# A change to a kernel

A Trainium2 kernel in raw Bass. Each change is traced through the code before it is run; then its result is given, and at the end why.

## The inputs

From the reference program:

~~~python
kernel_name = 'mk_vit_tower_postln_d1_tok_img768_r4_d61e68'
~~~

The reference program's inputs, by name, type and shape:

~~~text
x: float32 [64, 224, 224, 3]
L0_tok_W: float32 [192, 768]
L0_tok_b: float32 [192]
L0_tok_cls_token: float32 [1, 1, 192]
L0_tok_pos_embed: float32 [1, 197, 192]
L0_attn_w_in: float32 [768, 192]
L0_attn_w_conv: float32 [384, 1, 4]
L0_attn_w_xproj: float32 [33, 384]
L0_attn_w_dt: float32 [384, 1]
L0_attn_b_dt: float32 [384]
L0_attn_a_log: float32 [384, 16]
L0_attn_d_param: float32 [384]
L0_attn_w_out: float32 [192, 384]
L0_ffn_W_qkv: float32 [576, 192]
L0_ffn_b_qkv: float32 [576]
L0_ffn_W_gate: float32 [8, 192]
L0_ffn_b_gate: float32 [8]
L0_ffn_A: float32 [8, 16, 192]
L0_ffn_B_lora: float32 [8, 576, 16]
L0_ffn_W_proj: float32 [192, 192]
L0_ffn_b_proj: float32 [192]
~~~

## The kernel

This version passes the check below. Parts that the changes do not touch are left out, as marked.

~~~python
import concourse.bass as bass
from concourse import mybir
from contextlib import ExitStack
NB, SIDE, PATCH, CH = 64, 14, 16, 3
EMB, DIN, NST, NTAP = 192, 384, 16, 4
NEXP, RANK, ALPHA = 8, 16, 32
HEADS, HD = 12, 16
LTOK = SIDE * SIDE + 1
NPATCH = SIDE * SIDE
G = 2
NPAIR = NB // G
T = G * LTOK
TP = G * NPATCH
KP = CH * PATCH * PATCH // 128
DC = DIN // 128
ROWS = (LTOK + 1) // 2
NTILE = 2 * G
HSLOT = 32
HPC = 128 // HSLOT
HC = HEADS // HPC
QPC = 6
QC = HEADS // QPC
MROW = QPC * HD
PADW = 256
SCALE = float(HD) ** -0.5
EPS = 1e-5
LN_EXP_TABLES, SILU_TABLES = 6, 18
class Pair:
    def __init__(self, j, off):
        self.j, self.off = j, off
    def plus(self, d):
        return Pair(self.j, self.off + d)
    @property
    def parity(self):
        return self.off % 2
    def has(self, d):
        return self.j is not None or self.off + d >= 0
    @property
    def exists(self):
        return self.j is not None or 0 <= self.off < NPAIR
    def times(self, k, c):
        v = self.off * k + c
        return v if self.j is None else self.j * (2 * k) + v
class Order:
    def __init__(self, names):
        self.names = list(names)
        self.at = {n: k for k, n in enumerate(self.names)}
        assert len(self.at) == len(self.names)
        self.n = 0
    def step(self, name):
        assert self.names[self.n % len(self.names)] == name, (name, self.names[self.n % len(self.names)])
        self.n += 1
        return 1
    def count(self, pair, name):
        return pair.times(len(self.names), self.at[name] + 1)
def tower_kernel(nc, x, w_patch, pos, cls, b_patch, w_in, w_conv, w_proj_bc, w_proj_dt, w_dt, b_dt,
                 a_log, d_param, w_out, w_qk, w_v, w_gate, w_down, w_o, res0, res1, resb,
                 ident, swap, sel, kmask, vmask, rev, out):
    fp32, bf16 = mybir.dt.float32, mybir.dt.bfloat16
    ALU = mybir.AluOpType
    ACT = mybir.ActivationFunctionType
    AX = mybir.AxisListType
    ctx = ExitStack()
    with ctx:
        def sb(name, shape, dt=fp32):
            return ctx.enter_context(nc.sbuf_tensor(name, shape, dt))
        def sem(name):
            return ctx.enter_context(nc.semaphore(name))
        wpatch_sb = sb("wpatch_sb", [128, KP, EMB])
        pos_sb = [sb("pos0_sb", [128, LTOK]), sb("pos1_sb", [64, LTOK])]
        cls_sb = sb("cls_sb", [128, 2])
        bp_sb = sb("bp_sb", [128, 2])
        win_sb = sb("win_sb", [128, 2, 2 * DIN])
        conv_sb = sb("conv_sb", [128, DC, NTAP])
        wbc_sb = sb("wbc_sb", [128, DC, 96])
        wraw_sb = sb("wraw_sb", [128, DC, 1])
        wdt_sb = sb("wdt_sb", [128, DC])
        bdt_sb = sb("bdt_sb", [128, DC])
        negA = sb("negA", [128, DC, NST])
        d_sb = sb("d_sb", [128, DC])
        wout_sb = sb("wout_sb", [128, DC, EMB])
        wqk_sb = sb("wqk_sb", [128, 3, 2 * QC * 128])
        wv_sb = sb("wv_sb", [128, 3, EMB])
        wgate_sb = sb("wgate_sb", [128, 2, NEXP])
        wdown_sb = sb("wdown_sb", [128, 2, 128])
        wo_sb = sb("wo_sb", [128, HC, EMB])
        res0_sb = sb("res0_sb", [128, EMB])
        res1_sb = sb("res1_sb", [128, EMB])
        resb_sb = sb("resb_sb", [128, EMB])
        id_sb = sb("id_sb", [128, 128])
        swap_sb = sb("swap_sb", [128, 128])
        sel_sb = sb("sel_sb", [96, 2 * NST, 128], bf16)
        kmask_sb = sb("kmask_sb", [128, QPC])
        vmask_sb = sb("vmask_sb", [ROWS, 1])
        rev_sb = sb("rev_sb", [ROWS, NTILE, NEXP])
        xin = sb("xin", [128, KP, TP])
        hT = [[sb(f"hT{m}_{b}", [128, G, LTOK]) for m in range(2)] for b in range(2)]
        xpad = sb("xpad", [128, DC, G, LTOK + 3])
        cv = sb("cv", [128, DC, T])
        ex = sb("ex", [128, DC, T])
        xs = [sb(f"xs{b}", [128, DC, T]) for b in range(2)]
        sz = [sb(f"sz{b}", [128, DC, T]) for b in range(2)]
        dt = [sb(f"dt{b}", [128, DC, T]) for b in range(2)]
        dtx = [sb(f"dtx{b}", [128, DC, T]) for b in range(2)]
        bc = [sb(f"bc{b}", [96, T], bf16) for b in range(2)]
        bcrest = sb("bcrest", [64, T])
        NA, NU = 2, 4
        abar = [sb(f"abar{k}", [128, DC, G, LTOK]) for k in range(NA)]
        state = [sb(f"state{k}", [128, DC, T]) for k in range(NU)]
        b_sb = sb("b_sb", [128, 1, T])
        yacc = sb("yacc", [128, DC, T])
        y = sb("y", [128, DC, T])
        st = [sb(f"st{k}", [ROWS, NTILE, 6]) for k in range(2)]
        mv = [sb(f"mv{k}", [ROWS, NTILE, 2]) for k in range(2)]
        rs = [sb(f"rs{k}", [ROWS, NTILE]) for k in range(2)]
        shift = [sb(f"shift{k}", [ROWS, NTILE]) for k in range(2)]
        h1 = sb("h1", [ROWS, NTILE, PADW])
        h1T = [sb(f"h1T{m}", [128, T]) for m in range(2)]
        gk = [sb(f"gk{k}", [ROWS, NTILE, NEXP]) for k in range(5)]
        gs = sb("gs", [ROWS, NTILE])
        ad = sb("ad", [128, T])
        aw = sb("aw", [128, T])
        km = sb("km", [128, HEADS, T])
        q = sb("q", [128, QC, T])
        va = sb("va", [ROWS, NTILE, HEADS, HSLOT])
        mpad = sb("mpad", [ROWS, NTILE, QC * 128])
        pT = [sb(f"pT{k}", [ROWS, 2, HPC, LTOK]) for k in range(2)]
        wrank = pT[0][:].rearrange("p k h t -> p (k h t)")[:, 0:NTILE * 128]
        o = sb("o", [128, HC, T])
        rinv = km[:, 0:HC, :]
        fin = pT[1][:].rearrange("p k h t -> p (k h t)")[:, 0:NTILE * EMB].rearrange("p (t e) -> p t e", e=EMB)
        eps_sb = sb("eps_sb", [ROWS, 1])
        square_sb = sb("square_sb", [128, 1])
        PS = ctx.enter_context(nc.psum_tensor("PS", [128, 8, 512], fp32))
        BB, CB, AB, FB = 0, 2, 4, 7
        NBC, NAB = 2, 3
        s_load = sem("s_load")
        s_cast = sem("s_cast")
        s_setup = sem("s_setup")
        s_setup2 = sem("s_setup2")
        s_x = sem("s_x")
        s_apart = sem("s_apart")
        s_out = sem("s_out")
        steps = range(NST)
        POOL_TERMS = (2, 4, 6, 8)
        front_pe = sem("front_pe")
        f_pe = Order(["patch0", "patch1"] + [f"xz{m}" for m in range(6)] + ["raw", "bc"])
        front_act = sem("front_act")
        f_act = Order([f"xz{m}" for m in range(6)] + ["xs", "sz"]
                      + [f"abs{c}" for c in range(DC)] + [f"relu{c}" for c in range(DC)] + ["ep", "square", "lp"])
        SMALL = 2.0 ** -6
        front_dve = sem("front_dve")
        f_dve = Order(["hT0", "hT1"] + [f"conv{c}{j}" for c in range(DC) for j in range(NTAP)]
                      + [f"split{k}" for k in range(5)] + ["chosen"])
        front_pool = sem("front_pool")
        f_pool = Order(["series", "small", "large", "dt", "dtx"])
        b_broadcast = sem("b_broadcast")
        b_done = Order(steps)
        c_broadcast = sem("c_broadcast")
        c_done = Order(steps)
        state_summed = sem("state_summed")
        n_done = Order(steps)
        skip_term = sem("skip_term")
        k_done = Order(range(DC))
        input_term = sem("input_term")
        u_done = Order([n for n in steps if n not in POOL_TERMS])
        b_copied = sem("b_copied")
        bc_done = Order(POOL_TERMS)
        pool_term = sem("pool_term")
        pu_done = Order(POOL_TERMS)
        scanned = sem("scanned")
        h_done = Order(steps)
        c_applied = sem("c_applied")
        hc_done = Order(steps)
        decayed = sem("decayed")
        a_done = Order(steps)
        groups = [(g, j) for g in range(G) for j in range(HC)]
        smax = [(g, qt, hp) for g in range(G) for qt in range(2) for hp in range(HEADS // 2)]
        uses = [("out0", "a", "norm1"), ("out1", "a", "norm3"), ("proj0", "z", "fin1"), ("proj1", "z", "fin3"),
                ("h1T0", "a", "h1T0"), ("h1T1", "a", "h1T1"),
                ("gate", "d", "gd"), ("down", "a", "down"), ("spread", "d", "aw"),
                ("v0", "a", "v1"), ("v1", "a", "v3")]
        for j in range(QC):
            uses += [(f"k{j}", "a", f"k{j}{QPC - 1}"), (f"q{j}", "a", f"q{j}")]
        uses += [(f"s{k}", "d", f"max{k}") for k in range(len(smax))]
        uses += [(f"m{j}", "d", f"qm{j}") for j in range(QC)]
        seq = []
        for k in range(len(groups) + 1):
            if k < len(groups):
                seq += [("t", k, kt, hp) for kt in range(2) for hp in range(2)]
            if k >= 1:
                seq += [("pv", k - 1)]
        for s in seq:
            uses.append(("t%d%d%d" % s[1:], "a", "e%d%d%d" % s[1:]) if s[0] == "t" else (f"pv{s[1]}", "a", f"o{s[1]}"))
        uses += [(f"r{j}", "a", f"lr{j}") for j in range(HC)]
        turn = {u[0]: k for k, u in enumerate(uses)}
        gated = sem("gated")
        z_done = Order(["yz"])
        attn_pe = sem("attn_pe")
        a_pe = Order([u[0] for u in uses if u[1] != "z"])
        end_pe = sem("end_pe")
        z_pe = Order(["proj0", "proj1"])
        end_act = sem("end_act")
        z_act = Order(["ln2", "ln3"] + [f"fin{t}" for t in range(NTILE)])
        end_pool = sem("end_pool")
        z_pool = Order(["on"])
        end_dve = sem("end_dve")
        z_dve = Order([f"ft{t}" for t in range(NTILE)] + [f"fv{t}" for t in range(NTILE)] + ["shift"])
        attn_act = sem("attn_act")
        a_act = Order(["ln0", "ln1"] + [f"norm{t}" for t in range(NTILE)] + ["h1T0", "h1T1", "ge", "down"]
                      + [f"v{t}" for t in range(NTILE)]
                      + [n for j in range(QC) for n in [f"k{j}{i}" for i in range(QPC)] + [f"q{j}"]]
                      + [("e%d%d%d" % s[1:]) if s[0] == "t" else f"o{s[1]}" for s in seq]
                      + [f"lr{j}" for j in range(HC)] + ["er"])
        attn_dve = sem("attn_dve")
        a_dve = Order([f"st{t}" for t in range(NTILE)] + [f"mv{t}" for t in range(NTILE)]
                      + ["shift", "gmx", "gd", "gs", "gr", "gp"]
                      + [f"{a}0" for a in ("gm", "ge", "gc", "gt", "go")] + ["gx"]
                      + [f"{a}1" for a in ("gm", "ge", "gc", "gt", "go")] + ["gu", "gw", "gwr", "aw"]
                      + [f"max{k}" for k in range(len(smax))] + [f"qm{j}" for j in range(QC)])
        def apart(engine):
            engine.sem_inc(s_apart, 1)
        def bank(name):
            return AB + turn[name] % NAB
        def last_read(p, name):
            for d in (0, -1, -2):
                for i in reversed(range(turn[name] if d == 0 else len(uses))):
                    _, who, what = uses[i]
                    owner = p.plus(d - 1 if who == "z" else d)
                    if i % NAB != turn[name] % NAB or not owner.exists:
                        continue
                    if who == "z":
                        return end_act, z_act.count(owner, what)
                    if who == "a":
                        return attn_act, a_act.count(owner, what)
                    return attn_dve, a_dve.count(owner, what)
            return attn_dve, None
        def term_read(p, n):
            if n in POOL_TERMS:
                return pool_term, pu_done.count(p, n)
            return input_term, u_done.count(p, n)
        def b_read(p, n):
            if n in POOL_TERMS:
                return b_copied, bc_done.count(p, n)
            return input_term, u_done.count(p, n)
        def cols(tile):
            g, qt = tile // 2, tile % 2
            a = g * LTOK + qt * (LTOK - ROWS)
            return slice(a, a + ROWS)
        def flat(t):
            return t[:, :, :].rearrange("p c t -> p (c t)")
        def tok(h):
            return h[:, :, :].rearrange("p g t -> p (g t)")
        score_plan = [f"s{k}" for k in range(len(smax))]
        value_plan = [("t%d%d%d" % s[1:]) if s[0] == "t" else f"pv{s[1]}" for s in seq]
        FRONT = {"patch", "xz", "conv", "silu", "raw", "series", "bc", "log", "large", "chosen"}
        TAIL = {"on", "proj", "fin"}
        pe_plan = {0: ["patch0", "out0", "out1"], 1: ["proj"], 2: ["patch1", "h1T"], 3: ["gate", "xz0"],
                   4: ["spread", "v", "k0", "q0", "xz1"], 5: ["k1", "q1", "xz2", "xz3"],
                   6: score_plan[:3] + ["xz4"] + score_plan[3:6] + ["xz5"], 7: score_plan[6:14],
                   8: ["raw"] + score_plan[14:22],
                   9: score_plan[22:] + ["m", "bc"] + value_plan[:2],
                   10: value_plan[2:8], 11: value_plan[8:14], 12: value_plan[14:20], 13: value_plan[20:26],
                   14: value_plan[26:], 15: ["r"]}
        act_plan = {1: ["norm"], 2: ["fin"], 3: ["h1T", "gate"], 4: ["xz0", "v", "k0", "q0", "xz1"],
                    5: ["k1", "q1", "xz2", "xz3"], 6: ["xz4", "xz5"], 7: ["silu"],
                    8: ["raw"], 9: value_plan[:2], 10: ["log"] + value_plan[2:8], 11: value_plan[8:14], 12: value_plan[14:20],
                    13: value_plan[20:26], 14: value_plan[26:], 15: ["r"]}
        dve_plan = {0.6: ["yz"], 1.6: ["norm", "patch0"], 2.3: ["fin"], 2.6: ["patch1"], 3.3: ["gate"], 3.6: ["aw"],
                    4.6: ["conv0"],
                    5.6: ["conv1", "conv2"], 6.3: score_plan[:3], 6.6: score_plan[3:6],
                    7: score_plan[6:9], 7.3: score_plan[9:12], 7.6: score_plan[12:15],
                    8: score_plan[15:18], 8.3: score_plan[18:21], 8.6: score_plan[21:24],
                    9.3: ["m"], 10.3: ["bc"], 12.6: ["chosen"]}
        pool_plan = {0: ["on"], 9: ["series"], 10: ["large"], 13: ["chosen"]}
        def works(plan, n, f, a, z):
            for w in plan.get(n, []):
                p = z if w in TAIL else f if w.rstrip("0123456789") in FRONT else a
                if p:
                    yield w, p
        def program(engine, loop, part):
            def it(j, i, f=True, s=True, a=True, z=True):
                part(Pair(j, i + 1) if f else None, Pair(j, i) if s else None,
                     Pair(j, i - 1) if a else None, Pair(j, i - 2) if z else None)
            it(None, -1, s=False, a=False, z=False)
            it(None, 0, a=False, z=False)
            it(None, 1, z=False)
            it(None, 2)
            with engine.Fori(1, (NPAIR - 2) // 2) as j:
                it(j, 1)
                it(j, 2)
            it(None, NPAIR - 1, f=False)
            it(None, NPAIR, f=False, s=False)
            it(None, NPAIR + 1, f=False, s=False, a=False)
        NLOADS = 31
        block = ctx.enter_context(nc.Block())
        @block.sync
        def _(sp):
            loads = [(wpatch_sb[:], w_patch), (pos_sb[0][:], pos[0:128, :]), (pos_sb[1][:], pos[128:EMB, :]),
                     (cls_sb[:], cls), (bp_sb[:], b_patch), (win_sb[:], w_in), (conv_sb[:], w_conv),
                     (wbc_sb[:], w_proj_bc), (wraw_sb[:], w_proj_dt), (wdt_sb[:], w_dt), (bdt_sb[:], b_dt),
                     (negA[:], a_log), (d_sb[:], d_param), (wout_sb[:], w_out), (wqk_sb[:], w_qk),
                     (wv_sb[:], w_v), (wgate_sb[:], w_gate), (wdown_sb[:], w_down), (wo_sb[:], w_o),
                     (res0_sb[:], res0), (res1_sb[:], res1), (resb_sb[:], resb), (id_sb[:], ident),
                     (swap_sb[:], swap), (kmask_sb[:], kmask), (vmask_sb[:], vmask), (rev_sb[:], rev),
                     (state[0][0:96, :, :].rearrange("p c t -> p (c t)")[:, 0:1024], sel[:, 0:1024]),
                     (state[1][0:96, :, :].rearrange("p c t -> p (c t)")[:, 0:1024], sel[:, 1024:2048]),
                     (state[2][0:96, :, :].rearrange("p c t -> p (c t)")[:, 0:1024], sel[:, 2048:3072]),
                     (state[3][0:96, :, :].rearrange("p c t -> p (c t)")[:, 0:1024], sel[:, 3072:4096])]
            assert len(loads) == NLOADS
            for dst, src in loads:
                sp.dma_start(dst, src).then_inc(s_load, 16)
            def part(f, s, a, z):
                if f:
                    if f.has(-1):
                        sp.wait_ge(front_pe, f_pe.count(f.plus(-1), "patch1"))
                    src = x[f.off] if f.j is None else x[f.j * 2 + f.off]
                    sp.dma_start(xin[:], src).then_inc(s_x, 16)
                if z:
                    sp.wait_ge(end_act, z_act.count(z, "fin3"))
                    dst = out[z.off] if z.j is None else out[z.j * 2 + z.off]
                    sp.dma_start(dst[:, 0:ROWS, :].rearrange("g t e -> t g e"),
                                 fin[:, 0:NTILE:2, :]).then_inc(s_out, 16)
                    sp.dma_start(dst[:, ROWS:LTOK, :].rearrange("g t e -> t g e"),
                                 fin[1:ROWS, 1:NTILE:2, :]).then_inc(s_out, 16)
            program(sp, None, part)
            sp.wait_ge(s_out, 32 * NPAIR)
        @block.gpsimd
        def _(pool):
            pool.wait_ge(s_setup2, 2)
            def add_state(p, n):
                if n == 0:
                    pool.wait_ge(skip_term, k_done.count(p, DC - 1))
                else:
                    pool.wait_ge(state_summed, n_done.count(p, n - 1))
                pool.wait_ge(c_applied, hc_done.count(p, n))
                nc.gpsimd.tensor_tensor(flat(yacc), flat(yacc), flat(state[n % NU]),
                                        ALU.add).then_inc(state_summed, n_done.step(n))
            def term(p, n):
                pool.wait_ge(b_copied, bc_done.count(p, n))
                if n >= NU:
                    pool.wait_ge(state_summed, n_done.count(p, n - NU))
                elif p.has(-1):
                    pool.wait_ge(state_summed, n_done.count(p.plus(-1), NST + n - NU))
                nc.gpsimd.tensor_tensor(state[n % NU][:], dtx[p.parity][:], b_sb[:].to_broadcast([128, DC, T]),
                                        ALU.mult).then_inc(pool_term, pu_done.step(n))
            def end(z, what):
                pool.wait_ge(attn_act, a_act.count(z, "er"))
                nc.gpsimd.tensor_tensor(flat(o), flat(o), flat(rinv), ALU.mult).then_inc(end_pool, z_pool.step("on"))
            def front(f, what):
                b = f.parity
                if what == "large":
                    pool.wait_ge(front_act, f_act.count(f, "lp"))
                    apart(pool)
                    nc.gpsimd.tensor_scalar(flat(ex), flat(ex), -SMALL, 0.0, ALU.add,
                                            ALU.max).then_inc(front_pool, f_pool.step("large"))
                if what == "series":
                    pool.wait_ge(front_act, f_act.count(f, "square"))
                    apart(pool)
                    nc.gpsimd.tensor_scalar(flat(dtx[b]), flat(dtx[b]), 1.0 / 3, 1.0 - 9.0 / 48, ALU.mult,
                                            ALU.add).then_inc(front_pool, f_pool.step("series"))
                    pool.wait_ge(front_pool, f_pool.count(f, "series"))
                    if f.has(-2):
                        pool.wait_ge(decayed, a_done.count(f.plus(-2), NST - 1))
                    nc.gpsimd.tensor_tensor(flat(dt[b]), flat(dtx[b]), flat(ex),
                                            ALU.mult).then_inc(front_pool, f_pool.step("small"))
                if what == "chosen":
                    pool.wait_ge(front_dve, f_dve.count(f, "chosen"))
                    nc.gpsimd.tensor_tensor(flat(dt[b]), flat(dt[b]), flat(cv),
                                            ALU.add).then_inc(front_pool, f_pool.step("dt"))
                    pool.wait_ge(front_pool, f_pool.count(f, "dt"))
                    nc.gpsimd.tensor_tensor(flat(dtx[b]), flat(dt[b]), flat(xs[b]),
                                            ALU.mult).then_inc(front_pool, f_pool.step("dtx"))
            def part(f, s, a, z):
                for n in steps:
                    if s and n + 1 in POOL_TERMS:
                        term(s, n + 1)
                    if s and n >= 1:
                        add_state(s, n - 1)
                    for w, p in works(pool_plan, n, f, a, z):
                        (front if p is f else end)(p, w)
                if s:
                    add_state(s, NST - 1)
            program(pool, None, part)
        @block.scalar
        def _(act):
            act.wait_ge(s_load, 16 * NLOADS)
            def tables(number):
                nc.scalar.add_instruction(mybir.InstLoadActFuncSet(
                    name=nc.get_next_instruction_name(), engine=mybir.EngineType.Activation,
                    act_func_set_id=number, ins=[], outs=[]))
            tables(LN_EXP_TABLES)
            nc.scalar.activation(negA[:], negA[:], ACT.Exp).then_inc(s_cast, 1)
            def decay(p, n):
                if n == 0:
                    act.wait_ge(front_pool, f_pool.count(p, "dt"))
                if n >= NA:
                    act.wait_ge(scanned, h_done.count(p, n - NA))
                else:
                    if p.has(-1):
                        act.wait_ge(scanned, h_done.count(p.plus(-1), NST + n - NA))
                b = p.parity
                for c in range(DC):
                    last = nc.scalar.activation(
                        abar[n % NA][:, c, :, 1:], dt[b][:, c, :].rearrange("p (g t) -> p g t", g=G)[:, :, 1:],
                        ACT.Exp, scale=negA[:, c, n:n + 1])
                last.then_inc(decayed, a_done.step(n))
            def copy_b(p, n):
                act.wait_ge(b_broadcast, b_done.count(p, n))
                k = POOL_TERMS.index(n)
                if k:
                    act.wait_ge(pool_term, pu_done.count(p, POOL_TERMS[k - 1]))
                elif p.has(-1):
                    act.wait_ge(pool_term, pu_done.count(p.plus(-1), POOL_TERMS[-1]))
                nc.scalar.activation(b_sb[:, 0, :], PS[:, BB + n % NBC, 0:T],
                                     ACT.Copy).then_inc(b_copied, bc_done.step(n))
            def skip(p):
                if p.has(-1):
                    act.wait_ge(gated, z_done.count(p.plus(-1), "yz"))
                for c in range(DC):
                    nc.scalar.activation(yacc[:, c, :], xs[p.parity][:, c, :], ACT.Copy,
                                         scale=d_sb[:, c:c + 1]).then_inc(skip_term, k_done.step(c))
            def front(f, what):
                fbank = PS[:, FB, 0:T]
                if what[:2] == "xz":
                    m = int(what[2])
                    act.wait_ge(front_pe, f_pe.count(f, what))
                    if m < DC:
                        if f.has(-1):
                            act.wait_ge(front_dve, f_dve.count(f.plus(-1), f"conv{DC - 1}{NTAP - 1}"))
                        nc.scalar.activation(xpad[:, m, :, 3:], fbank.rearrange("p (g t) -> p g t", g=G),
                                                        ACT.Copy).then_inc(front_act, f_act.step(what))
                    else:
                        if f.has(-2):
                            act.wait_ge(gated, z_done.count(f.plus(-2), "yz"))
                        nc.scalar.activation(sz[f.parity][:, m - DC, :], fbank, ACT.Copy).then_inc(front_act, f_act.step(what))
                if what == "silu":
                    b = f.parity
                    tables(SILU_TABLES)
                    act.wait_ge(front_dve, f_dve.count(f, f"conv{DC - 1}{NTAP - 1}"))
                    if f.has(-2):
                        act.wait_ge(skip_term, k_done.count(f.plus(-2), DC - 1))
                    act.wait_ge(front_act, f_act.count(f, "xz5"))
                    nc.scalar.activation(flat(xs[b]), flat(cv), ACT.Silu).then_inc(front_act, f_act.step("xs"))
                    nc.scalar.activation(flat(sz[b]), flat(sz[b]), ACT.Silu).then_inc(front_act, f_act.step("sz"))
                    tables(LN_EXP_TABLES)
                if what == "raw":
                    act.wait_ge(front_pe, f_pe.count(f, "raw"))
                    act.wait_ge(front_act, f_act.count(f, "xs"))
                    if f.has(-1):
                        act.wait_ge(front_pool, f_pool.count(f.plus(-1), "dtx"))
                    for c in range(DC):
                        nc.scalar.activation(ex[:, c, :], fbank, ACT.Abs, scale=wdt_sb[:, c:c + 1],
                                                        bias=bdt_sb[:, c:c + 1]).then_inc(front_act, f_act.step(f"abs{c}"))
                    for c in range(DC):
                        nc.scalar.activation(cv[:, c, :], fbank, ACT.Relu, scale=wdt_sb[:, c:c + 1],
                                                        bias=bdt_sb[:, c:c + 1]).then_inc(front_act, f_act.step(f"relu{c}"))
                    act.wait_ge(front_act, f_act.count(f, f"abs{DC - 1}"))
                    nc.scalar.activation(flat(ex), flat(ex), ACT.Exp, scale=-1.0).then_inc(front_act, f_act.step("ep"))
                    act.wait_ge(front_act, f_act.count(f, "ep"))
                    if f.has(-2):
                        act.wait_ge(pool_term, pu_done.count(f.plus(-2), POOL_TERMS[-1]))
                        act.wait_ge(input_term, u_done.count(f.plus(-2), NST - 1))
                    nc.scalar.activation(flat(dtx[f.parity]), flat(ex), ACT.Square,
                                         bias=square_sb[:]).then_inc(front_act, f_act.step("square"))
                if what == "log":
                    act.wait_ge(front_pool, f_pool.count(f, "small"))
                    nc.scalar.activation(flat(dtx[f.parity]), flat(ex), ACT.Ln, bias=1.0).then_inc(front_act, f_act.step("lp"))
            def attn(a, what):
                if what == "norm":
                    act.wait_ge(attn_dve, a_dve.count(a, f"mv{NTILE - 1}"))
                    nc.scalar.activation(rs[0][:], mv[0][:, :, 1], ACT.Ln, bias=eps_sb[:]).then_inc(attn_act, a_act.step("ln0"))
                    act.wait_ge(attn_act, a_act.count(a, "ln0"))
                    nc.scalar.activation(rs[0][:], rs[0][:], ACT.Exp, scale=-0.5).then_inc(attn_act, a_act.step("ln1"))
                    if a.has(-1):
# ... lines 476 to 552 left out
            def part(f, s, a, z):
                if s:
                    decay(s, 0)
                for n in steps:
                    if s and n + 1 in POOL_TERMS:
                        copy_b(s, n + 1)
                    if s and n + 1 < NST:
                        decay(s, n + 1)
                    if s and n == 1:
                        skip(s)
                    for w, p in works(act_plan, n, f, a, z):
                        (front if p is f else attn)(p, w)
            program(act, None, part)
        @block.vector
        def _(dve):
            TT, TS, STT = nc.vector.tensor_tensor, nc.vector.tensor_scalar, nc.vector.scalar_tensor_tensor
# ... lines 569 to 595 left out
            def term(p, n):
                if n == 0:
                    dve.wait_ge(front_pool, f_pool.count(p, "dtx"))
                dve.wait_ge(b_broadcast, b_done.count(p, n))
                if n >= NU:
                    dve.wait_ge(state_summed, n_done.count(p, n - NU))
                else:
                    if p.has(-1):
                        dve.wait_ge(state_summed, n_done.count(p.plus(-1), NST + n - NU))
                bb = PS[:, BB + n % NBC:BB + n % NBC + 1, 0:T].to_broadcast([128, DC, T])
                TT(state[n % NU][:], dtx[p.parity][:], bb, ALU.mult).then_inc(input_term, u_done.step(n))
            def times_c(p, n):
                dve.wait_ge(c_broadcast, c_done.count(p, n))
                dve.wait_ge(scanned, h_done.count(p, n))
                cb = PS[:, CB + n % NBC:CB + n % NBC + 1, 0:T].to_broadcast([128, DC, T])
                TT(state[n % NU][:], state[n % NU][:], cb, ALU.mult).then_inc(c_applied, hc_done.step(n))
            def scan(p, n):
                dve.wait_ge(decayed, a_done.count(p, n))
                term_done, count = term_read(p, n)
                dve.wait_ge(term_done, count)
                nc.vector.tensor_tensor_scan(
                    flat(state[n % NU]), abar[n % NA][:].rearrange("p c g t -> p (c g t)"), flat(state[n % NU]),
                    0.0, ALU.mult, ALU.add).then_inc(scanned, h_done.step(n))
            def front(f, what):
# ... lines 620 to 641 left out
                if what == "bc":
# ... lines 643 to 652 left out
                    nc.vector.tensor_copy(bc[b][0:32, :], bcrest[0:32, :]).then_inc(front_dve, f_dve.step("split4"))
                if what == "chosen":
                    dve.wait_ge(front_pool, f_pool.count(f, "large"))
                    apart(dve)
                    nc.vector.copy_predicated(flat(dt[b]), flat(ex).bitcast(mybir.dt.uint32), flat(dtx[b])).then_inc(front_dve, f_dve.step("chosen"))
            def attn(a, what):
                b = a.parity
                V = nc.vector
# ... lines 661 to 686 left out
                    def wide(v):
                        return v[:].rearrange("p (t o) -> p t o", o=1).to_broadcast([ROWS, NTILE, NEXP])
# ... lines 689 to 741 left out
            def part(f, s, a, z):
                if s:
                    term(s, 0)
                for n in steps:
                    if s and n + 1 < NST and n + 1 not in POOL_TERMS:
                        term(s, n + 1)
                    for w, p in works(dve_plan, n, f, a, z):
# ... lines 749 to 761 left out
        def _(pe):
            MM = nc.tensor.matmul
            pe.wait_ge(s_setup2, 2)
            pe.wait_ge(s_setup, 2)
            def b_row(p, n):
                if n == 0:
                    pe.wait_ge(front_dve, f_dve.count(p, "split4"))
                if n >= NBC:
                    reader, count = b_read(p, n - NBC)
                    pe.wait_ge(reader, count)
                elif p.has(-1):
                    reader, count = b_read(p.plus(-1), NST + n - NBC)
                    pe.wait_ge(reader, count)
                MM(PS[:, BB + n % NBC, 0:T], sel_sb[:, n, :], bc[p.parity][:],
                   start=True, stop=True).then_inc(b_broadcast, b_done.step(n))
            def c_row(p, n):
                if n >= NBC:
                    pe.wait_ge(c_applied, hc_done.count(p, n - NBC))
                elif p.has(-1):
                    pe.wait_ge(c_applied, hc_done.count(p.plus(-1), NST + n - NBC))
                MM(PS[:, CB + n % NBC, 0:T], sel_sb[:, NST + n, :], bc[p.parity][:],
                   start=True, stop=True).then_inc(c_broadcast, c_done.step(n))
            def front(f, what):
# ... lines 785 to 798 left out
                if what[:2] == "xz":
# ... lines 800 to 805 left out
                    MM(PS[:, FB, 0:T], win_sb[0:65, 1, 128 * m:128 * m + 128], tok(hT[b][1])[0:65, :],
                                 start=False, stop=True).then_inc(front_pe, f_pe.step(what))
                if what in ("raw", "bc"):
                    pe.wait_ge(front_act, f_act.count(f, "xs" if what == "raw" else f"relu{DC - 1}"))
                    rows = 128 if what == "raw" else 96
                    for c in range(DC):
                        w = wraw_sb[:, c, :].to_broadcast([128, 128]) if what == "raw" else wbc_sb[:, c, :]
                        last = MM(PS[0:rows, FB, 0:T], w, xs[b][:, c, :], start=(c == 0), stop=(c == DC - 1))
                    last.then_inc(front_pe, f_pe.step(what))
            def attn(a, what):
# ... lines 816 to 828 left out
                if what == "proj":
                    for k in range(2):
                        reader, count = last_read(a.plus(1), f"proj{k}")
                        if count is not None:
                            pe.wait_ge(reader, count)
                        pe.wait_ge(end_pool, z_pool.count(a, "on"))
                        for t in (2 * k, 2 * k + 1):
                            dst = PS[0:ROWS, bank(f"proj{k}"), (t % 2) * EMB:(t % 2 + 1) * EMB]
# ... lines 837 to 952 left out
            def part(f, s, a, z):
                if s:
                    b_row(s, 0)
                    b_row(s, 1)
                for n in steps:
                    if s:
                        if n + 2 < NST:
                            b_row(s, n + 2)
                        c_row(s, n)
                    for w, p in works(pe_plan, n, f, a, z):
                        (front if p is f else attn)(p, w)
            program(pe, None, part)
_NAMES = ["x", "w_patch", "pos", "cls", "b_patch", "w_in", "w_conv", "w_proj_bc", "w_proj_dt", "w_dt", "b_dt",
# ... lines 966 to 969 left out
    def chunks(w, bias=None):
        k, n = w.shape
        kc = -(-k // 128)
        a = np.zeros((kc * 128, n), np.float32)
        a[:k] = w
        if bias is not None:
            a[k] = bias
        return np.ascontiguousarray(a.reshape(kc, 128, n).transpose(1, 0, 2))
# ... lines 978 to 997 left out
    def slots(w):
        a = np.zeros((w.shape[0], 2 * QC, 128), np.float32)
        a[:, :, :MROW] = w[:, :2 * EMB].reshape(w.shape[0], 2 * QC, MROW)
        return a
# ... lines 1002 to 1033 left out
def kernel(**inputs):
# ... lines 1035 to 1041 left out
    for name, a in laid.items():
        arrays[f"in_{name}_dram"] = a
        args.append(nc.dram_tensor(f"in_{name}_dram", a.shape, _mybir.dt.from_np(a.dtype), kind="ExternalInput").ap())
    args.append(nc.dram_tensor("out_0_dram", (NPAIR, G, LTOK, EMB), _mybir.dt.float32, kind="ExternalOutput").ap())
# ... lines 1046 to 1049 left out
~~~

## The check

Each version is built for the chip and then run in the instruction-level simulator with its race detector on. The run must end, and the outputs must be finite and agree with the reference within bounds. A version can fail by a data race, a semaphore race, a deadlock, NaN or inf, wrong values, a read of memory that it has not written, or a refusal by the build. The simulator fills memory that was never written with NaN and refuses most reads of bytes that still belong to an earlier tile.

## Change 1, to the kernel above

~~~diff
--- before.py
+++ after.py
@@ -142,7 +142,7 @@
         s_apart = sem("s_apart")
         s_out = sem("s_out")
         steps = range(NST)
-        POOL_TERMS = (2, 4, 6, 8)
+        POOL_TERMS = (1, 3, 5, 7, 9)
         front_pe = sem("front_pe")
         f_pe = Order(["patch0", "patch1"] + [f"xz{m}" for m in range(6)] + ["raw", "bc"])
         front_act = sem("front_act")
@@ -264,7 +264,7 @@
                    14: value_plan[26:], 15: ["r"]}
         act_plan = {1: ["norm"], 2: ["fin"], 3: ["h1T", "gate"], 4: ["xz0", "v", "k0", "q0", "xz1"],
                     5: ["k1", "q1", "xz2", "xz3"], 6: ["xz4", "xz5"], 7: ["silu"],
-                    8: ["raw"], 9: value_plan[:2], 10: ["log"] + value_plan[2:8], 11: value_plan[8:14], 12: value_plan[14:20],
+                    8: ["raw"], 9: value_plan[:2], 10: value_plan[2:8] + ["log"], 11: value_plan[8:14], 12: value_plan[14:20],
                     13: value_plan[20:26], 14: value_plan[26:], 15: ["r"]}
         dve_plan = {0.6: ["yz"], 1.6: ["norm", "patch0"], 2.3: ["fin"], 2.6: ["patch1"], 3.3: ["gate"], 3.6: ["aw"],
                     4.6: ["conv0"],
@@ -272,7 +272,7 @@
                     7: score_plan[6:9], 7.3: score_plan[9:12], 7.6: score_plan[12:15],
                     8: score_plan[15:18], 8.3: score_plan[18:21], 8.6: score_plan[21:24],
                     9.3: ["m"], 10.3: ["bc"], 12.6: ["chosen"]}
-        pool_plan = {0: ["on"], 9: ["series"], 10: ["large"], 13: ["chosen"]}
+        pool_plan = {0: ["on"], 9: ["series"], 11: ["large"], 13: ["chosen"]}
         def works(plan, n, f, a, z):
             for w in plan.get(n, []):
                 p = z if w in TAIL else f if w.rstrip("0123456789") in FRONT else a
~~~

### Trace

1. The hunks in order.
 - `POOL_TERMS` goes from `(2, 4, 6, 8)` to `(1, 3, 5, 7, 9)`. It touches `b_sb`, `state[1]` and `state[3]`, bank BB+1, and the counts of `b_copied`, `pool_term` and `input_term`.
 - `act_plan` slot 10: `"log"` moves behind `value_plan[2:8]`. It touches `ex`, `dtx[f.parity]` and `front_act` "lp".
 - `pool_plan`: `"large"` moves from slot 10 to slot 11. It touches `ex` and `front_pool` "large".

2. Counts. `bc_done` and `pu_done` now have 5 names per pair. `u_done` has 11: 0, 2, 4, 6, 8, 10 to 15. ACT's slots 0, 2, 4, 6, 8 call `copy_b` for 1, 3, 5, 7, 9, and Pool's `term` calls match. DVE issues term(0), then 2, 4, 6, 8, 10 to 15. Each `Order.step` assertion holds, and term 15 remains a DVE term, so `u_done.count(..., NST - 1)` exists.

3. Bank reuse with NBC = 2. b_row(3) writes BB+1 after `b_read(p, 1)`, which is b_copied, count 1 in pair 0. b_row(2) writes BB+0 after input_term(0). For the next pair b_row(0) and b_row(1) wait on input_term 14 and 15. ACT reads BB+1 only, while DVE's even terms read BB+0. Closed by `pe.wait_ge(reader, count)`.

4. `b_sb`: copy_b(3) waits pool_term(1), copy_b(9) waits pool_term(7), and copy_b(1) of pair p waits pool_term of 9 in p-1. Single buffer, every overwrite ordered.

5. `state` slots: Pool term(5) writes state[1] after `state_summed` of term 1. Term(9) waits for 5. The scan waits `term_read`, which gives pool_term for odd n up to 9. Could Pool block itself? term(n+1) in slot n needs state_summed(n-3), issued in slot n-2. No cycle.

6. Who orders the read of `dtx` in Pool's first term? `term` waits only `b_copied` and, with a previous pair, `state_summed`. In the old version the first Pool term was 2: b_copied(2) needs b_broadcast(2), b_row(2) waits input_term(0), and DVE's term(0) has `dve.wait_ge(front_pool, f_pool.count(p, "dtx"))`. That chain carried the dtx completion.

7. The same chain for n = 1, pair 0. `it(None, -1)` ends Pool's front with the "dtx" multiply in slot 13, which writes `dtx[0]`; s is None, so no add_state follows it. `it(None, 0)` starts with Pool's `term(s, 1)`, which reads `dtx[0]`. `p.has(-1)` is 0 - 1 >= 0, false, so state_summed is not waited on. Only b_copied >= 1 remains. copy_b(1) waits b_broadcast(1). b_row(1) has no reader wait in pair 0; b_row(0) before it waits front_dve "split4", from slot 10.3, before "chosen". ACT's decay(s, 0) before copy_b waits front_pool "dt", one short of "dtx". DVE's term(0), the waiter on "dtx", is not in this chain. No semaphore path reaches from the dtx write to the read.

8. Does the Pool queue itself close it? The write and the read are consecutive Pool instructions. The Trainium skill (GPSIMD Engine Reference) says each core starts the next instruction when its own share is finished and that completion does not hold back the next one; its measured stale case is a read of another core's partitions, and here the partitions match. That makes silicon staleness uncertain. However, this kernel waits for its own Pool results everywhere else: `pool.wait_ge(front_pool, f_pool.count(f, "dt"))` before reading dt on the same lanes, likewise "series" before "small", and state_summed(n-1) before yacc. The Bass rules also say same-engine waits are often required. The read in step 7 is the one without a wait, so a detector working from semaphores has nothing to order it.

9. Later pairs: term(1) waits `state_summed` of (p-1, 13), whose add_state is queued after the dtx multiply. With FIFO per core, its completion implies dtx's. So pair 0 is the bare case.

10. The move of log: ACT runs value work, then Ln into `dtx` from `ex` after "small". Pool's "large" rewrites `ex` after "lp". DVE's "chosen" at 12.6 waits "large", reached after add_state(10), which needs times_c(10). DVE's slot body is partly left out, but slot 10's C product does not depend on the slot 12 work in any printed line. PE's value matmuls in slot 10 need b_row(12), hence input_term(10), and c_row(10), hence c_applied(8). No wait on "lp" or "large" among them, so no cycle is seen.

11. Weighing. Hunks two and three close. The first hunk loses the transitive dtx ordering because the first Pool term precedes the first bank reuse. The unordered pair is met at the start of pair 0's scan, on every schedule. Values would probably be right in program order, so the forecast is a data race report on `dtx0`, the doubt being whether same-engine Pool order is credited.

Verdict before the run: it fails with a data race (chance of passing: 14 in 100).

### Result

The version failed with a data race.

~~~text
RaceCondition: Single-core race (core 0)
READ(dtx0) without proper synchronization with prior op WRITE(dtx0) which is Pool instruction #10, but this READ is only synchronized with Pool instructions through #9.
Prior Instruction I-176 :  PL TensorTensor wait:S[front_pool]>=4 out=[dt.float32@dtx0_set:[[1182, 128], [1, 1182]]] in=[dt.float32@dt0_set:[[1182, 128], [1, 1182]], dt.float32@xs0_set:[[1182, 128], [1, 1182]]] op=AluOpType.mult  update:S[front_pool]++1
Current Instruction I-178 :  PL TensorTensor wait:S[b_copied]>=1 out=[dt.float32@state1_set:[[1182, 128], [1, 1182]]] in=[dt.float32@dtx0_set:[[1182, 128], [1, 1182]], dt.float32@b_sb_set:[[394, 128], [0, 3], [1, 394]]] op=AluOpType.mult  update:S[pool_term]++1
~~~

## Trying a fix

Step 7 found it: I-176, Pool instruction #10, is the "dtx" multiply into `dtx0`; I-178 is `term(s, 1)`, whose sole wait `b_copied>=1` covers Pool only through #9. The repair must supply the missing `front_pool` "dtx" wait at the first Pool term.

~~~diff
--- before.py
+++ after.py
@@ -338,4 +338,6 @@
                                         ALU.add).then_inc(state_summed, n_done.step(n))
             def term(p, n):
+                if n == POOL_TERMS[0]:
+                    pool.wait_ge(front_pool, f_pool.count(p, "dtx"))
                 pool.wait_ge(b_copied, bc_done.count(p, n))
                 if n >= NU:
~~~

The wait counts the "dtx" multiply before term 1 reads `dtx`, and Pool's later terms follow it. That multiply is queued one iteration earlier, so the wait cannot block on itself, and every later `front_pool` increment follows the wait in Pool's queue. No semaphore or count is added. The remaining risk is a second fault behind the first, from the moved `"log"` and `"large"` or from left-out lines; a pass is expected. Chance of passing: 88 in 100.

The patched version passed the check.

The pass confirms the missing order at Pool's first term; the patched version was not run on a chip. The patch cures the fault with a completion wait and keeps all three hunks, including five Pool terms. By step 9 later pairs already have this order, so there the wait is likely redundant, which no run tested. The wait need not stand at the first Pool term, as the text before the patch says it must: if ACT's `decay(p, 0)` waited for "dtx" in place of "dt", `b_copied` would carry the same order, which no run tested.

## Why change 1 failed

The deciding rule comes from the message: Pool queue order alone is not credited, so a semaphore path or an explicit drain must cover the write even when the same engine reads it next. Before the change, bank reuse behind DVE's term(0) carried that path to Pool's first term.

Chip harm is unclear. Both accesses use 128 partitions, so each Q7 core reads what it wrote itself; the GPSIMD page's measured stale read concerns another core's partitions.

The trace in hindsight. The forecast was right, and steps 6 and 7 decided it: the lost path through DVE's term(0), and the pair 0 read covered only through "dt".

The result settles step 8's doubt for the check: the detector does not credit Pool's queue order. Whether silicon reads stale stays open. Step 10 rested partly on left-out lines of DVE's part and the value matmuls. The patched version keeps the moved "log" and "large", so its pass supports that step's finding of no cycle in the simulator.

To carry over. When a change makes an earlier term the first consumer on an engine, retrace the semaphore path from each operand's last write to that read in the first pair, where `has(-1)` drops waits. For the check, a write by the same Pool queue needs such a path, or an explicit drain, too.
